# A change to a kernel

A Trainium2 kernel in raw Bass for eight cores. Each change is traced through the code before it is run; then its result is given, and at the end why.

## The inputs

The reference program's inputs, by name, type and shape, before any split over the cores:

~~~text
L0_attn_x: float32 [8, 2048, 1024]
L0_attn_time_decay: float32 [1024]
L0_attn_time_first: float32 [1024]
L0_attn_time_mix_k: float32 [1, 1, 1024]
L0_attn_time_mix_v: float32 [1, 1, 1024]
L0_attn_time_mix_r: float32 [1, 1, 1024]
L0_attn_W_k: float32 [1024, 1024]
L0_attn_W_v: float32 [1024, 1024]
L0_attn_W_r: float32 [1024, 1024]
L0_attn_W_o: float32 [1024, 1024]
L0_ffn_wqkv: float32 [2, 1024, 1536]
L0_ffn_q_scale: float32 [2, 64]
L0_ffn_k_scale: float32 [2, 64]
L0_ffn_wo: float32 [2, 512, 1024]
L0_ffn_ln_g: float32 [2, 1024]
L0_ffn_ln_b: float32 [2, 1024]
L0_ffn_w1: float32 [2, 1024, 5460]
L0_ffn_b1: float32 [2, 5460]
L0_ffn_w2: float32 [2, 2730, 1024]
L0_ffn_b2: float32 [2, 1024]
~~~

## The kernel

This version passes the check below. Parts that the changes do not touch are left out, as marked.

~~~python
import math
import numpy as np
from contextlib import ExitStack
import concourse.bass as bass
import concourse.mybir as mybir
from concourse.bass_utils import run_bass_kernel_spmd
F32 = mybir.dt.float32
BF16 = mybir.dt.bfloat16
AF = mybir.ActivationFunctionType
ALU = mybir.AluOpType
AX = mybir.AxisListType
T = 2048
# ... lines 13 to 24 left out
NT = T // 128
NPS = 4 * NF
NEG = -1.0e30
RING = 8
# ... lines 29 to 73 left out
        self.sem = sem
# ... lines 75 to 77 left out
    def tick(self, *name):
        self.n += 1
        if name:
            self.table[name] = self.n
        return 1
    def at(self, *name):
        return self.table.get(name, 1) if self.dry else self.table[name]
# ... lines 85 to 91 left out
def build(nc):
# ... lines 93 to 115 left out
    with es:
        sem = lambda nm: es.enter_context(nc.semaphore(nm))
        pe_done, dve_done, act_done, pool_done = (
            Done(sem("pe_done")), Done(sem("dve_done")),
            Done(sem("act_done")), Done(sem("pool_done")))
# ... lines 121 to 130 left out
        yt_in = [[sem(f"yt{l}{k}_in") for k in range(4)] for l in range(2)]
# ... lines 132 to 197 left out
        class Attn:
            def __init__(self, l):
# ... lines 200 to 205 left out
                self.KR = asb("KR", [128, 4, RING, 128], BF16)
                self.VR = asb("VR", [128, RING, 512], BF16)
# ... lines 208 to 211 left out
                self.QKB = asb("QKB", [128, 2, 1024], BF16)
                self.PRB = asb("PRB", [128, 2, 2, 640], BF16)
                self.PTB = asb("PTB", [128, 2, 2, 640], BF16)
                self.OTK = asb("OTK", [128, 2, 512], BF16)
                self.OF = asb("OF", [128, 2, 4, 128], BF16)
                self.YT = asb("YT", [128, 4, D], BF16)
                self.HQ = asb("HQ", [128, 2, CH, 128], BF16)
                self.RT = asb("RT", [128, 2, 4, 256], F32)
                self.QKS = asb("QKS", [128, 256], F32)
                self.SS = asb("SS", [128, 2, 16], F32)
                self.RN = asb("RN", [128, 4, 16], F32)
                self.MX = asb("MX", [128, 2, 2], F32)
                self.NB = asb("NB", [128, 2, 2], F32)
                self.SM = asb("SM", [128, 2, 8], F32)
                self.RC = asb("RC", [128, 2, 8], F32)
                self.YR = asb("YR", [128, 3, D], F32)
                self.PS = pa.enter_context(
                    nc.psum_tensor(f"psa_l{l}", [128, 4096], F32))
                pa.close()
            def bank(self, b):
                return self.PS[:, 512 * b:512 * b + 512]
            def slot(self, hp):
                return 1536 if hp == 3 else 0
            def score(self, hp):
                return self.PS[:, self.slot(hp):self.slot(hp) + 1280]
            def spare(self, hp):
                o = self.slot(hp) + 1280
                return self.PS[:, o:o + 256].bitcast(BF16)
            def qkv(self, n, i):
                return self.bank(i if n == 0 else 3 + i)
# ... lines 242 to 248 stand in the diff
                return self.bank(7)
        class Ffn:
            def __init__(self, l):
                pb = ExitStack()
                bsb = lambda nm, shp, dty: pb.enter_context(
                    nc.sbuf_tensor(nm + f"_l{l}", shp, dty))
                self.W1G = [None] * 6
                for g in (4, 5, 0, 1, 2, 3):
                    self.W1G[g] = bsb(f"W1G{g}", [128, CH, 1024 if g < 5 else 512], BF16)
                self.W2P = bsb("W2P", [128, NJ, 1024], BF16)
                self.HACT = bsb("HACT", [128, NJ, FT], BF16)
                self.HB = bsb("HB", [128, CH, FT], BF16)
                self.ZN = bsb("ZN", [128, 4, D], BF16)
                self.YL = bsb("YL", [128, 2, D], F32)
                self.YS = bsb("YS", [128, 3, D], F32)
                self.B2 = bsb("B2B", [128, D], F32)
                self.GE = bsb("GE", [128, 2, FT], BF16)
                self.X1 = bsb("X1T", [128, 2, D], BF16)
                self.BS = bsb("BS", [128, 4, 12], F32)
                self.MV = bsb("MV", [128, 4, 4], F32)
                ps = lambda nm, w, dty: pb.enter_context(
                    nc.psum_tensor(f"{nm}_l{l}", [128, w], dty))
                self.BA = [ps(f"ba{i}", 512, F32) for i in range(2)]
                self.BG = [ps(f"bg{i}", 512, F32) for i in range(2)]
                self.BY = [ps(f"by{i}", 512, F32) for i in range(2)]
                self.TP = [ps(f"tp{i}", 1024, BF16) for i in range(2)]
                pb.close()
        A, F = [], []
        for l in range(2):
            A.append(Attn(l))
# ... lines 279 to 295 left out
        for t_ in range(NT):
            ROT[rot_t(t_)] = ("ht", t_)
# ... lines 298 to 317 left out
        def out_pe(pe, g):
# ... lines 319 to 324 left out
            for half in range(2):
                for kc in range(CH):
                    i = pe.matmul(PO[:, 512 * half:512 * half + 512],
                                  WKVR[:, bb % 2, kc, tc * 128:tc * 128 + 128],
                                  WO[:, kc, 512 * half:512 * half + 512],
                                  start=(kc == 0), stop=(kc == CH - 1))
                i.then_inc(pe_done.sem, pe_done.tick("o", g, half))
# ... lines 332 to 346 left out
                    if p == 0:
                        pe.wait_ge(dve_done.sem, dve_done.at("mix", 1, b))
                    if b == 0 and p % 2 == 0:
                        pe.wait_ge(wv_in[p // 2], 16)
                    for j in range(2):
                        rot_free_pe(pe, rot_v(ps, j))
                        gemm_pe(pe, rot(rot_v(ps, j)), WV, XV, 2 * p + j, "v", ps, j)
                    if p == 0:
                        pe.wait_ge(dve_done.sem, dve_done.at("mix", 2, b))
                    if b == 0 and p % 2 == 0:
                        pe.wait_ge(wr_in[p // 2], 16)
                    for j in range(2):
                        rot_free_pe(pe, rot_r(ps, j))
                        gemm_pe(pe, rot(rot_r(ps, j)), WR, XR, 2 * p + j, "r", ps, j)
                    if ps + 5 < NT:
                        tr_pe(pe, ps + 5)
                if 0 <= ps - 5 < NT:
                    out_pe(pe, ps - 5)
        def window(n):
            ch = []
            for kk in range(5):
                c = n - 4 + kk
                if c < 0:
                    continue
                mask = "maskA" if kk == 0 else "maskB" if kk == 4 else None
                ch.append((c % RING, mask))
            return ch
# ... lines 374 to 390 stand in the diff
                elif n > 2:
                    pe.wait_ge(act_done.sem, act_done.at("ex", l, n - 3, 3, 1))
            for kc in range(CH):
                i = pe.matmul(R.qkv(n, w), R.HQ[:, n % 2, kc, :],
                              R.WQKV[:, kc, 512 * w:512 * w + 512],
                              start=(kc == 0), stop=(kc == CH - 1))
            i.then_inc(pe_done.sem, pe_done.tick("g" + "qkv"[w], l, n))
        def qk_tr(pe, dst, src):
            for c in range(4):
                i = pe.transpose(dst[:, c * 128:c * 128 + 128],
                                 src[:, c * 128:c * 128 + 128], cbf("ident"))
            return i
        def score_pe(pe, l, n, hp):
            R = A[l]
            S = R.score(hp)
            ch = window(n)
            if hp == 0:
                pe.wait_ge(act_done.sem, act_done.at("kr", l, n))
# ... lines 409 to 434 stand in the diff
            for h in range(2):
                i0 = 0
                while i0 < len(ch):
                    i1 = i0 + 1
                    while (i1 < len(ch) and ch[i1][0] == ch[i1 - 1][0] + 1
                           and (640 * h + 128 * i1) % 512):
                        i1 += 1
                    c0, c1 = 640 * h + 128 * i0, 640 * h + 128 * i1
                    masked = [m for m in range(i0, i1) if ch[m][1]]
                    i = pe.matmul(S[:, c0:c1], R.QZ[:, h, hp, n % 3, :],
                                  R.KR[:, hp, ch[i0][0]:ch[i0][0] + i1 - i0, :],
                                  start=True, stop=not masked)
                    for m in masked:
                        cm = 640 * h + 128 * m
                        i = pe.matmul(S[:, cm:cm + 128], cbf("ident"), cbf(ch[m][1]),
                                      start=False, stop=m == masked[-1])
                    i0 = i1
            i.then_inc(pe_done.sem, pe_done.tick("s", l, n, hp))
        def ptr_pe(pe, l, n, hp, h):
            R = A[l]
            nk = len(window(n))
            u = 4 * n + hp
            pe.wait_ge(act_done.sem, act_done.at("ex", l, n, hp, h))
            if h:
                pe.wait_ge(act_done.sem, act_done.at("pt", l, n, hp, 0))
            elif u:
                pe.wait_ge(dve_done.sem, dve_done.at("pt", l, (u - 1) // 4, (u - 1) % 4, 1))
                if hp == 1 and n:
                    pe.wait_ge(act_done.sem, act_done.at("of", l, n - 1))
            for kk in range(nk):
                i = pe.transpose(R.ptr()[:, kk * 128:kk * 128 + 128],
                                 R.PRB[:, u % 2, h, kk * 128:kk * 128 + 128],
                                 cbf("ident"))
            i.then_inc(pe_done.sem, pe_done.tick("tp", l, n, hp, h))
        def pv_pe(pe, l, n, hp):
            R = A[l]
            ch = window(n)
            if hp == 0:
# ... lines 473 to 479 stand in the diff
                else:
                    pe.wait_ge(dve_done.sem, dve_done.at("pt", l, n, hp, 1))
                hh = 2 * hp + h
                for kk in range(len(ch)):
                    i = pe.matmul(R.o()[:, hh * 64:hh * 64 + 64],
                                  R.PTB[:, hp % 2, h, kk * 128:kk * 128 + 128],
                                  R.VR[:, ch[kk][0], hh * 64:hh * 64 + 64],
                                  start=(kk == 0), stop=(kk == len(ch) - 1))
            i.then_inc(pe_done.sem, pe_done.tick("pv", l, n, hp))
        def ot_pe(pe, l, n):
            R = A[l]
            pe.wait_ge(dve_done.sem, dve_done.at("on", l, n))
            pe.wait_ge(dve_done.sem, dve_done.at("pt", l, n + 1, 0, 1) if n + 1 < NT
# ... lines 493 to 498 stand in the diff
                pe.wait_ge(act_done.sem, act_done.at("of", l, n))
                if n + 3 < NT:
                    pe.wait_ge(dve_done.sem, dve_done.at("t2", l, n + 3, 1))
                    pe.wait_ge(act_done.sem, act_done.at("sq", l, n + 3, 0))
                else:
                    pe.wait_ge(act_done.sem, act_done.at("ex", l, n if n + 1 == NT else n, 3, 1))
            for kc in range(4):
                i = pe.matmul(R.wo(half), R.OF[:, n % 2, kc, :],
                              R.WOF[:, kc, half * 512:half * 512 + 512],
                              start=(kc == 0), stop=(kc == 3))
            i.then_inc(pe_done.sem, pe_done.tick("wo", l, n, half))
        def attn_pe(pe, l):
            R = A[l]
            for n in range(3):
                hq_pe(pe, l, n)
            pe.wait_ge(wa_in[l], 32)
            for n in range(2):
                for w in range(3):
                    qkv_pe(pe, l, n, w)
            pe.wait_ge(pool_done.sem, pool_done.at("qb", l, 0))
            qk_tr(pe, R.ptr()[:, 0:512], R.QKB[:, 0, 0:512])
            pe.wait_ge(dve_done.sem, dve_done.at("kb", l, 0))
            qk_tr(pe, R.ptr()[:, 512:1024], R.QKB[:, 0, 512:1024]
                  ).then_inc(pe_done.sem, pe_done.tick("qkt", l, 0))
            score_pe(pe, l, 0, 0)
            for n in range(NT):
                ahead = n + 2 < NT
                if ahead:
                    qkv_pe(pe, l, n + 2, 0)
                if n:
                    pv_pe(pe, l, n - 1, 3)
                ptr_pe(pe, l, n, 0, 0)
                ptr_pe(pe, l, n, 0, 1)
                score_pe(pe, l, n, 1)
                if ahead:
                    qkv_pe(pe, l, n + 2, 1)
                if n:
                    ot_pe(pe, l, n - 1)
                if ahead:
                    qkv_pe(pe, l, n + 2, 2)
                pv_pe(pe, l, n, 0)
# ... lines 540 to 551 stand in the diff
                ptr_pe(pe, l, n, 2, 1)
                if n + 1 < NT:
                    score_pe(pe, l, n + 1, 0)
                ptr_pe(pe, l, n, 3, 0)
                pv_pe(pe, l, n, 2)
                ptr_pe(pe, l, n, 3, 1)
            pv_pe(pe, l, NT - 1, 3)
            ot_pe(pe, l, NT - 1)
            wo_pe(pe, l, NT - 1, 0)
            wo_pe(pe, l, NT - 1, 1)
        def zt_pe(pe, l, fb, p):
            R = F[l]
            pe.wait_ge(dve_done.sem, dve_done.at("zn", l, fb, 2 * p + 1))
            for half in range(2):
                if fb or p:
                    pe.wait_ge(dve_done.sem,
                               dve_done.at("hb", l, fb if p else fb - 1, 1 - p, half))
                for tt in range(2):
                    for cc in range(4):
                        c = half * 4 + cc
                        i = pe.transpose(
                            R.TP[half][:, cc * 256 + tt * 128:cc * 256 + tt * 128 + 128],
                            R.ZN[:, 2 * p + tt, c * 128:c * 128 + 128], cbf("ident"))
                i.then_inc(pe_done.sem, pe_done.tick("zt", l, fb, p, half))
        def ffn_pe(pe, l):
            R = F[l]
            zt_pe(pe, l, 0, 0)
            zt_pe(pe, l, 0, 1)
            for fb in range(NF):
                pe.wait_ge(dve_done.sem, dve_done.at("hb", l, fb, 1, 1))
                for j in range(NJ):
# ... lines 583 to 589 left out
                    for bank, s_ in ((R.BG[jp], 2 * j + 1), (R.BA[jp], 2 * j)):
                        for kc in range(CH):
                            i = pe.matmul(bank[:],
# ... lines 593 to 600 left out
                for tc in range(4):
                    for half in range(2):
                        first = tc == 0 and half == 0
# ... lines 604 to 607 left out
                        elif fb or tc:
                            pe.wait_ge(dve_done.sem,
                                       dve_done.at("ys", l, fb, tc - 1, half) if tc
                                       else dve_done.at("ys", l, fb - 1, 3, 1))
                        for j in range(NJ):
                            if first and j >= NJ - 2:
                                pe.wait_ge(dve_done.sem, dve_done.at("hact", l, fb, j))
                            i = pe.matmul(R.BY[half][:],
                                          R.HACT[:, j, tc * 128:tc * 128 + 128],
                                          R.W2P[:, j, half * 512:half * 512 + 512],
                                          start=(j == 0), stop=(j == NJ - 1))
                        i.then_inc(pe_done.sem, pe_done.tick("w2", l, fb, tc, half))
# ... lines 620 to 656 left out
        def dx_v(v, b):
            v.wait_ge(act_done.sem, act_done.at("ht", 4 * b + 3))
# ... lines 659 to 774 left out
                p = ps % 4
                g = ps - 6
                if ps < NPS:
                    decay_v(v, ps)
                if 0 <= g < NT:
                    ln2_v(v, g)
                if 1 <= ps <= NPS:
                    wkv_v(v, ps - 1)
                if ps + 6 < NT:
                    ln1_v(v, ps + 6)
                last = p == 3 and ps + 1 < NPS
                if last:
                    dx_v(v, ps // 4 + 1)
                if 0 <= g < NT and not last:
                    z_v(v, g)
                if ps < NPS:
                    state_v(v, ps)
                if last:
                    mix_v(v, 0, ps // 4 + 1)
                    if 0 <= g < NT:
                        z_v(v, g)
                    mix_v(v, 1, ps // 4 + 1)
                    mix_v(v, 2, ps // 4 + 1)
        def hq_v(v, l, n):
            R = A[l]
            v.wait_ge(pe_done.sem, pe_done.at("ht", l, n))
            if n >= 2:
# ... lines 802 to 808 stand in the diff
            qk = R.qkv(n, w).rearrange("p (h d) -> p h d", h=8)
            t1 = R.T1[:, p, 512 * w:512 * w + 512].rearrange("p (h d) -> p h d", h=8)
            t2 = R.T2[:, p, 512 * w:512 * w + 512].rearrange("p (h d) -> p h d", h=8)
            rt = R.RT[:, n // 4 % 2, n % 4, :].rearrange("p (s w d) -> p s w d", s=2, w=2)
            v.wait_ge(pe_done.sem, pe_done.at("g" + "qkv"[w], l, n))
            if w == 0:
                v.wait_ge(pool_done.sem, pool_done.at("rt", l, n // 4))
                if n >= 2:
                    v.wait_ge(pool_done.sem, pool_done.at("ka", l, n - 2))
                    v.wait_ge(dve_done.sem, dve_done.at("kb", l, n - 2))
            v.wait_ge(act_done.sem, act_done.at("sq", l, n, w))
            v.tensor_tensor(t1, qk, rt[:, 0, w].unsqueeze(1).to_broadcast([128, 8, 64]),
                            ALU.mult).then_inc(dve_done.sem, dve_done.tick())
            v.tensor_tensor(t2[:, :, 0:32], qk[:, :, 32:64],
                            rt[:, 1, w, 0:32].unsqueeze(1).to_broadcast([128, 8, 32]),
                            ALU.mult).then_inc(dve_done.sem, dve_done.tick())
            v.tensor_tensor(t2[:, :, 32:64], qk[:, :, 0:32],
                            rt[:, 1, w, 32:64].unsqueeze(1).to_broadcast([128, 8, 32]),
                            ALU.mult).then_inc(dve_done.sem, dve_done.tick("t2", l, n, w))
        def ss_v(v, l, n):
            R = A[l]
            v.wait_ge(act_done.sem, act_done.at("sq", l, n, 1))
            if n >= 2:
                v.wait_ge(act_done.sem, act_done.at("rn", l, n - 2))
            v.reduce_sum(R.SS[:, n % 2, :], R.SQ[:].rearrange("p (h d) -> p h d", h=16),
                         axis=AX.X).then_inc(dve_done.sem, dve_done.tick("sr", l, n))
            v.wait_ge(dve_done.sem, dve_done.at("sr", l, n))
            v.tensor_scalar_max(R.SS[:, n % 2, :], R.SS[:, n % 2, :], 1e-24
                                ).then_inc(dve_done.sem, dve_done.tick("ss", l, n))
        def kb_v(v, l, n):
            R = A[l]
# ... lines 840 to 847 stand in the diff
                            ALU.mult
                            ).then_inc(dve_done.sem, dve_done.tick("kb", l, n))
        def max_v(v, l, n, hp):
            R = A[l]
            u = 4 * n + hp
            nk = 128 * len(window(n))
            v.wait_ge(pe_done.sem, pe_done.at("s", l, n, hp))
            if u >= 2:
                v.wait_ge(act_done.sem, act_done.at("ex", l, (u - 2) // 4, (u - 2) % 4, 1))
                v.wait_ge(dve_done.sem, dve_done.at("nb", l, (u - 2) // 4, (u - 2) % 4))
            v.reduce_max(R.MX[:, u % 2, :],
                         R.score(hp).rearrange("p (h k) -> p h k", h=2)[:, :, 0:nk],
                         axis=AX.X, negate=True
                         ).then_inc(dve_done.sem, dve_done.tick("mx", l, n, hp))
            v.wait_ge(dve_done.sem, dve_done.at("mx", l, n, hp))
            v.tensor_tensor(R.NB[:, u % 2, :], R.MX[:, u % 2, :],
                            R.RN[:, n % 4, 2 * hp:2 * hp + 2], ALU.mult
                            ).then_inc(dve_done.sem, dve_done.tick("nb", l, n, hp))
        def pt_v(v, l, n, hp):
            R = A[l]
            nk = 128 * len(window(n))
            u = 4 * n + hp
            v.wait_ge(pe_done.sem, pe_done.at("tp", l, n, hp, 1))
            if u >= 2:
                v.wait_ge(pe_done.sem, pe_done.at("pv", l, (u - 2) // 4, (u - 2) % 4))
            v.tensor_copy(R.PTB[:, u % 2, 1, 0:nk], R.ptr()[:, 0:nk]
                          ).then_inc(dve_done.sem, dve_done.tick("pt", l, n, hp, 1))
        def on_v(v, l, n):
            R = A[l]
            v.wait_ge(act_done.sem, act_done.at("ex", l, n, 3, 1))
# ... lines 878 to 884 left out
                            R.o().rearrange("p (h d) -> p h d", h=8),
                            R.RC[:, n % 2, :].unsqueeze(2).to_broadcast([128, 8, 64]),
                            ALU.mult
                            ).then_inc(dve_done.sem, dve_done.tick("on", l, n))
        def ya_v(v, l, n, half):
            R = A[l]
            if half == 0:
                v.wait_ge(yr_in[l][n % 3], 16 * (n // 3 + 1))
            v.wait_ge(pe_done.sem, pe_done.at("wo", l, n, half))
            yr = R.YR[:, n % 3, half * 512:half * 512 + 512]
            v.tensor_tensor(yr, yr, R.wo(half), ALU.add
                            ).then_inc(dve_done.sem, dve_done.tick("ya", l, n, half))
        def attn_v(v, l):
            for n in range(3):
                hq_v(v, l, n)
                if n < 2:
                    rope_v(v, l, n, 0)
                    rope_v(v, l, n, 1)
                    ss_v(v, l, n)
            kb_v(v, l, 0)
            kb_v(v, l, 1)
            max_v(v, l, 0, 0)
            for n in range(NT):
                ahead = n + 2 < NT
                if n:
                    on_v(v, l, n - 1)
                pt_v(v, l, n, 0)
# ... lines 912 to 927 stand in the diff
                    ss_v(v, l, n + 2)
                if n + 1 < NT:
                    max_v(v, l, n + 1, 0)
                pt_v(v, l, n, 3)
                if ahead:
                    kb_v(v, l, n + 2)
            on_v(v, l, NT - 1)
            ya_v(v, l, NT - 1, 0)
            ya_v(v, l, NT - 1, 1)
        def lnstat_v(v, R, src, k, *name):
            for h in range(2):
                v.wait_ge(dve_done.sem, dve_done.n)
                v.bn_stats(R.BS[:, k, 6 * h:6 * h + 6], src[:, 512 * h:512 * h + 512]
                           ).then_inc(dve_done.sem, dve_done.tick())
            v.wait_ge(dve_done.sem, dve_done.n)
            v.bn_aggr(R.MV[:, k, 0:2], R.BS[:, k, :]
                      ).then_inc(dve_done.sem, dve_done.tick(*name))
        def zs_v(v, l, fb, p):
            R = F[l]
            for k in range(2):
                v.wait_ge(yl_in[l][k], 32 * (2 * fb + p + 1))
                lnstat_v(v, R, R.YL[:, k, :], k, "zv", l, fb, 2 * p + k)
        def zn_v(v, l, fb, p):
            R = F[l]
            v.wait_ge(act_done.sem, act_done.at("zr", l, fb, p))
            if fb:
                v.wait_ge(pe_done.sem, pe_done.at("zt", l, fb - 1, p, 1))
# ... lines 955 to 961 left out
        def hb_v(v, l, fb, p):
            R = F[l]
            for half in range(2):
                v.wait_ge(pe_done.sem, pe_done.at("zt", l, fb, p, half))
                for cc in range(4):
                    c = half * 4 + cc
                    v.wait_ge(dve_done.sem, dve_done.n)
                    v.tensor_scalar(R.HB[:, c, p * 256:p * 256 + 256],
                                    R.TP[half][:, cc * 256:cc * 256 + 256],
                                    smw(f"lng{l}")[:, c:c + 1],
                                    smw(f"lnb{l}")[:, c:c + 1], ALU.mult, ALU.add
                                    ).then_inc(dve_done.sem,
                                               dve_done.tick("hb", l, fb, p, half))
        def ffn_v(v, l):
# ... lines 976 to 981 left out
            for fb in range(NF):
# ... lines 983 to 996 left out
                for tc in range(4):
                    n = 4 * fb + tc
                    for half in range(2):
                        v.wait_ge(pe_done.sem, pe_done.at("w2", l, fb, tc, half))
                        v.wait_ge(pool_done.sem, pool_done.at("yb2", l, n))
                        v.wait_ge(dve_done.sem, dve_done.n)
                        ys = R.YS[:, n % 3, half * 512:half * 512 + 512]
                        v.tensor_tensor(ys, ys, R.BY[half][:], ALU.add
                                        ).then_inc(dve_done.sem,
                                                   dve_done.tick("ys", l, fb, tc, half))
# ... lines 1007 to 1034 left out
        def ht_s(s, t):
# ... lines 1036 to 1040 left out
            s.activation(H[:, b % 2, :, 2 + tc * 128:2 + tc * 128 + 128],
                         rot(rot_t(t)).bitcast(BF16).rearrange("p (c n) -> p c n", c=CH),
                         AF.Copy).then_inc(act_done.sem, act_done.tick("ht", t))
        def sc_s(s, m, b):
# ... lines 1045 to 1047 left out
            for c in range(CH):
                s.wait_ge(dve_done.sem, dve_done.at("dx", b, c // 4))
                s.activation(X[:, c, :], DX[:, c, :], AF.Copy, scale=TM[:, m, c:c + 1]
                             ).then_inc(act_done.sem, act_done.tick("sc", m, b))
        def vr_s(s, ps):
# ... lines 1053 to 1055 left out
            for j in range(2):
                s.wait_ge(pe_done.sem, pe_done.at("v", ps, j))
                s.activation(VT[:, k, j, :], rot(rot_v(ps, j)), AF.Copy
# ... lines 1059 to 1131 left out
                    y0_s(s, g)
                if ps < NPS:
                    rq_s(s, ps)
                if last:
                    if 0 <= g < NT:
                        y0_s(s, g)
                    sc_s(s, 1, ps // 4 + 1)
                    sc_s(s, 2, ps // 4 + 1)
        def sq_s(s, l, n, w):
            R = A[l]
            s.wait_ge(pe_done.sem, pe_done.at("g" + "qkv"[w], l, n))
            if n and w == 0:
                s.wait_ge(dve_done.sem, dve_done.at("sr", l, n - 1))
            s.activation(R.SQ[:, 512 * w:512 * w + 512], R.qkv(n, w), AF.Square
                         ).then_inc(act_done.sem, act_done.tick("sq", l, n, w))
        def vr_s2(s, l, n):
            R = A[l]
            s.wait_ge(pe_done.sem, pe_done.at("gv", l, n))
            s.activation(R.VR[:, n % RING, :], R.qkv(n, 2), AF.Copy
                         ).then_inc(act_done.sem, act_done.tick("vr", l, n))
        def rn_s(s, l, n):
            R = A[l]
            s.wait_ge(dve_done.sem, dve_done.at("ss", l, n))
            if n >= 4:
                s.wait_ge(dve_done.sem, dve_done.at("nb", l, n - 4, 3))
            s.activation(R.RN[:, n % 4, :], R.SS[:, n % 2, :], AF.Ln
                         ).then_inc(act_done.sem, act_done.tick("ln", l, n))
# ... lines 1159 to 1187 stand in the diff
            u = 4 * n + hp
            nk = 128 * len(window(n))
            S = R.score(hp)
            if h == 0:
                s.wait_ge(dve_done.sem, dve_done.at("nb", l, n, hp))
                if u >= 2:
                    s.wait_ge(pe_done.sem, pe_done.at("tp", l, (u - 2) // 4, (u - 2) % 4, 1))
                if n >= 2 and hp == 0:
                    s.wait_ge(dve_done.sem, dve_done.at("rc", l, n - 2))
            s.activation(R.PRB[:, u % 2, h, 0:nk], S[:, 640 * h:640 * h + nk],
                         AF.Exp, bias=R.NB[:, u % 2, h:h + 1],
                         scale=R.RN[:, n % 4, 2 * hp + h:2 * hp + h + 1],
                         accum_out=R.SM[:, n % 2, 2 * hp + h:2 * hp + h + 1]
                         ).then_inc(act_done.sem, act_done.tick("ex", l, n, hp, h))
        def pt_s(s, l, n, hp):
            R = A[l]
            nk = 128 * len(window(n))
            u = 4 * n + hp
            s.wait_ge(pe_done.sem, pe_done.at("tp", l, n, hp, 0))
            if u >= 2:
                s.wait_ge(pe_done.sem, pe_done.at("pv", l, (u - 2) // 4, (u - 2) % 4))
            s.activation(R.PTB[:, u % 2, 0, 0:nk], R.ptr()[:, 0:nk], AF.Copy
                         ).then_inc(act_done.sem, act_done.tick("pt", l, n, hp, 0))
        def of_s(s, l, n):
            R = A[l]
            s.wait_ge(pe_done.sem, pe_done.at("ot", l, n))
            if n >= 2:
                s.wait_ge(pe_done.sem, pe_done.at("wo", l, n - 2, 1))
            s.activation(R.OF[:, n % 2, :, :],
                         R.ptr()[:, 0:512].rearrange("p (c n) -> p c n", c=4), AF.Copy
                         ).then_inc(act_done.sem, act_done.tick("of", l, n))
        def attn_s(s, l):
            for n in range(2):
                sq_s(s, l, n, 0)
                sq_s(s, l, n, 1)
                vr_s2(s, l, n)
                rn_s(s, l, n)
            qz_s(s, l, 0)
            kr_s(s, l, 0)
            for n in range(NT):
                ahead = n + 2 < NT
                ex_s(s, l, n, 0, 0)
                ex_s(s, l, n, 0, 1)
                pt_s(s, l, n, 0)
                if ahead:
                    sq_s(s, l, n + 2, 0)
                    sq_s(s, l, n + 2, 1)
                if n:
                    of_s(s, l, n - 1)
                ex_s(s, l, n, 1, 0)
# ... lines 1238 to 1250 stand in the diff
                if ahead:
                    rn_s(s, l, n + 2)
                pt_s(s, l, n, 3)
            of_s(s, l, NT - 1)
        def rstd_s(s, R, k, w, ready, *name):
            s.wait_ge(dve_done.sem, ready)
            s.wait_ge(act_done.sem, act_done.n)
            s.activation(R.MV[:, k:k + w, 2:3], R.MV[:, k:k + w, 1:2], AF.Ln,
                         bias=smw("eps")).then_inc(act_done.sem, act_done.tick())
            s.wait_ge(act_done.sem, act_done.n)
            s.activation(R.MV[:, k:k + w, 2:3], R.MV[:, k:k + w, 2:3], AF.Exp,
                         scale=-0.5).then_inc(act_done.sem, act_done.tick(*name))
        def ffn_s(s, l):
            R = F[l]
            for p in range(2):
                rstd_s(s, R, 0, 2, dve_done.at("zv", l, 0, 2 * p + 1), "zr", l, 0, p)
            for fb in range(NF):
                for j in range(NJ):
                    jp = j % 2
                    s.wait_ge(pe_done.sem, pe_done.at("w1g", l, fb, j))
                    if fb or j >= 2:
                        s.wait_ge(dve_done.sem,
                                  dve_done.at("hact", l, fb, j - 2) if j >= 2
                                  else dve_done.at("hact", l, fb - 1, NJ - 2 + j))
                    s.wait_ge(act_done.sem, act_done.n)
                    s.activation(R.GE[:, jp, :], R.BG[jp][:], AF.Gelu,
                                 bias=smw(f"b1i{l}")[:, 2 * j + 1:2 * j + 2]
# ... lines 1278 to 1320 left out
        def front_g(g):
            g.dma_start(out=CBF[:], in_=cstbf_h[:, 0:ncres]).then_inc(cbf_in, 16)
            for h in range(2):
                for W, src, done in ((WK, wkT_h, wk_in), (WV, wvT_h, wv_in),
                                     (WR, wrT_h, wr_in)):
                    g.dma_start(out=W[:, :, 512 * h:512 * h + 512],
                                in_=src.rearrange("(c p) o -> p c o", p=128)
# ... lines 1328 to 1339 left out
            for ps in range(NPS + 6):
# ... lines 1341 to 1345 left out
                if ps % 4 == 2 and ps + 2 < NPS:
                    b = ps // 4 + 1
                    g.wait_ge(act_done.sem, act_done.at("ht", 4 * b - 1))
                    if b >= 2:
                        g.wait_ge(dve_done.sem, dve_done.at("dx", b - 2, 1))
                    g.tensor_copy(H[:, b % 2, :, 1:2], H[:, 1 - b % 2, :, FT + 1:FT + 2]
                                  ).then_inc(pool_done.sem, pool_done.tick("hc", b))
                if ps + 6 < NT:
                    n1_g(g, ps + 6)
                if 0 <= q < NT:
                    negmean_g(g, MV3[:, q % 2, :], act_done.at("r3", q), "n3", q)
                if ps < NPS:
                    carry2_g(g, ps)
        def wait_stores(e, sems, n):
            for k in range(len(sems)):
                uses = (n - k + len(sems) - 1) // len(sems)
                if uses > 0:
                    e.wait_ge(sems[k], 16 * uses)
        def wof_g(g, l):
            g.dma_start(out=A[l].WOF[:], in_=wof_h[l].rearrange("(kc p) o -> p kc o", p=128)
                        ).then_inc(wa_in[l], 16)
        def wa_g(g, l):
            g.dma_start(out=A[l].WQKV[:], in_=wqkv_h[l].rearrange("(c p) o -> p c o", p=128)
                        ).then_inc(wa_in[l], 16)
            if l == 0:
                wof_g(g, 0)
        def yt_g(g, l, n):
# ... lines 1373 to 1379 stand in the diff
                        ).then_inc(yt_in[l][n % 4], 16)
        def rt_g(g, l, fb):
            R = A[l]
            g.wait_ge(rot_in[l][fb % 2], 16 * (fb // 2 + 1))
            if fb == 0:
                g.wait_ge(qks_in[l], 16)
            rt = R.RT[:, fb % 2, :, :]
            g.tensor_tensor(rt, rt, R.QKS[:].unsqueeze(1).to_broadcast([128, 4, 256]),
                            ALU.mult
                            ).then_inc(pool_done.sem, pool_done.tick("rt", l, fb))
        def qkb_g(g, l, n):
            R = A[l]
# ... lines 1392 to 1399 stand in the diff
            g.tensor_tensor(R.T1[:, p, 512:1024], R.T1[:, p, 512:1024],
                            R.T2[:, p, 512:1024], ALU.add
                            ).then_inc(pool_done.sem, pool_done.tick("ka", l, n))
        def attn_g(g, l):
            R = A[l]
            if l == 0:
                wait_stores(g, x1_out, NT)
                wait_stores(g, y0_out, NT)
                wa_g(g, 0)
                g.wait_ge(zero_out, 32)
            else:
                g.wait_ge(pe_done.sem, pe_done.at("w2", 0, NF - 1, 3, 1))
                wait_stores(g, yf_out[0], 4 * NF)
                wof_g(g, 1)
            for n in range(4):
                yt_g(g, l, n)
            for h in range(2):
                g.memset(R.QZ[64 - 64 * h:128 - 64 * h, h, :, :, :], 0.0
                         ).then_inc(pool_done.sem, pool_done.tick("qz", l, h))
                g.wait_ge(pool_done.sem, pool_done.at("qz", l, h))
            rt_g(g, l, 0)
            qkb_g(g, l, 0)
            qkb_g(g, l, 1)
            for n in range(4, 7):
                yt_g(g, l, n)
            for n in range(NT):
                if n % 4 == 1 and n + 4 < NT:
# ... lines 1427 to 1507 left out
        def yr_y(y, l, n):
            if n >= 3:
                y.wait_ge(ya_out[l][n % 3], 16 * (n // 3))
            y.dma_start(out=A[l].YR[:, n % 3, :],
                        in_=ya_h[1 + n * 128:1 + n * 128 + 128, :]
                        ).then_inc(yr_in[l][n % 3], 16)
        def rt_y(y, l, fb):
            if fb >= 2:
                y.wait_ge(dve_done.sem, dve_done.at("t2", l, 4 * fb - 5, 1))
            y.dma_start(out=A[l].RT[:, fb % 2, :, :],
# ... lines 1518 to 1520 left out
        def attn_y(y, l):
            R = A[l]
# ... lines 1523 to 1714 left out
~~~

## The check

Each version is built for the chip and then run in the instruction-level simulator with its race detector on. The run must end, and the outputs must be finite and agree with the reference within bounds. A version can fail by a data race, a semaphore race, a deadlock, NaN or inf, wrong values, a read of memory that it has not written, or a refusal by the build. The simulator fills memory that was never written with NaN and refuses most reads of bytes that still belong to an earlier tile. The race detector takes semaphore waits and drains, with what follows from them, as order. Queue order serves between TensorE's matmuls and transposes, except in the row-tile case below; on another engine it does not order a compute instruction's write after an earlier compute instruction's read, whatever the distance. It also counts as data races, when nothing orders them, two engines on one PSUM bank and 32-partition quadrant, reads included; two matmuls from different row tiles of one tiling mode into one bank and quadrant; and two Pool instructions in which different Q7 cores both read or both write the same 16 partitions, the cores being counted from each operand's start partition. A wait on an engine's compute instruction covers its earlier compute instructions. Most reads of SBUF or PSUM bytes last written under another tensor's name are refused, padding included.

## Change 1, to the kernel above

~~~diff
--- before.py
+++ after.py
@@ -242,7 +242,9 @@
             def wo(self, half):
                 return self.bank(3 + half)
             def hqt(self, n):
-                return self.bank((2, 5, 7)[n] if n < 3 else 5).bitcast(BF16)
+                return self.bank((2, 5, 7)[n]).bitcast(BF16)
+            def qkt(self):
+                return self.bank(5).bitcast(BF16)
             def ptr(self):
                 return self.bank(6).bitcast(BF16)
             def o(self):
@@ -374,17 +376,18 @@
         def hq_pe(pe, l, n):
             R = A[l]
             pe.wait_ge(yt_in[l][n % 4], 32 * (n // 4 + 1))
-            if n >= 3:
-                pe.wait_ge(act_done.sem, act_done.at("vr", l, n - 1))
-                pe.wait_ge(dve_done.sem, dve_done.at("hq", l, n - 1))
             for c in range(CH):
                 i = pe.transpose(R.hqt(n)[:, c * 128:c * 128 + 128],
                                  R.YT[:, n % 4, c * 128:c * 128 + 128], cbf("ident"))
             i.then_inc(pe_done.sem, pe_done.tick("ht", l, n))
+        def hq_half(pe, l, n, half):
+            R = A[l]
+            pe.wait_ge(yt_in[l][n % 4], 32 * (n // 4 + 1))
+            qk_tr(pe, R.spare(1 + half), R.YT[:, n % 4, 512 * half:512 * half + 512])
         def qkv_pe(pe, l, n, w):
             R = A[l]
             if w == 0:
-                pe.wait_ge(dve_done.sem, dve_done.at("hq", l, n))
+                pe.wait_ge(dve_done.sem, dve_done.at("hq", l, n, 1))
                 if n == 2:
                     pe.wait_ge(dve_done.sem, dve_done.at("t2", l, 1, 1))
                     pe.wait_ge(act_done.sem, act_done.at("sq", l, 1, 0))
@@ -409,26 +412,26 @@
                 pe.wait_ge(act_done.sem, act_done.at("qz", l, n))
                 if n:
                     pe.wait_ge(act_done.sem, act_done.at("ex", l, n - 1, 2, 1))
+                    if n + 2 < NT:
+                        pe.wait_ge(dve_done.sem, dve_done.at("hq", l, n + 2, 1))
                 else:
                     pe.wait_ge(dve_done.sem, dve_done.at("t2", l, 0, 1))
                     pe.wait_ge(act_done.sem, act_done.at("sq", l, 0, 0))
                     pe.wait_ge(pool_done.sem, pool_done.at("qz", l, 1))
             elif hp == 1:
                 pe.wait_ge(act_done.sem, act_done.at("ex", l, n, 0, 1))
-                if n + 1 < NT:
-                    pe.wait_ge(dve_done.sem, dve_done.at("kb", l, n + 1))
-                    qk_tr(pe, R.spare(1), R.QKB[:, (n + 1) % 2, 512:1024])
+                if n + 3 < NT:
+                    hq_half(pe, l, n + 3, 0)
             elif hp == 2:
                 pe.wait_ge(act_done.sem, act_done.at("ex", l, n, 1, 1))
-                if n + 1 < NT:
-                    pe.wait_ge(act_done.sem, act_done.at("kr", l, n + 1))
-                    pe.wait_ge(pool_done.sem, pool_done.at("qb", l, n + 1))
-                    qk_tr(pe, R.spare(2), R.QKB[:, (n + 1) % 2, 0:512])
+                if n + 3 < NT:
+                    pe.wait_ge(dve_done.sem, dve_done.at("hq", l, n + 3, 0))
+                    hq_half(pe, l, n + 3, 1)
             else:
                 if n:
                     pe.wait_ge(dve_done.sem, dve_done.at("ya", l, n - 1, 1))
-                if n + 3 < NT:
-                    pe.wait_ge(dve_done.sem, dve_done.at("hq", l, n + 3))
+                if n + 1 < NT:
+                    pe.wait_ge(act_done.sem, act_done.at("kr", l, n + 1))
                 if n == 0:
                     pe.wait_ge(dve_done.sem, dve_done.at("t2", l, 2, 1))
                     pe.wait_ge(act_done.sem, act_done.at("vr", l, 2))
@@ -473,7 +476,7 @@
                 if n:
                     pe.wait_ge(dve_done.sem, dve_done.at("on", l, n - 1))
                 else:
-                    pe.wait_ge(dve_done.sem, dve_done.at("hq", l, 2))
+                    pe.wait_ge(dve_done.sem, dve_done.at("hq", l, 2, 1))
             for h in range(2):
                 if h == 0:
                     pe.wait_ge(act_done.sem, act_done.at("pt", l, n, hp, 0))
@@ -493,6 +496,17 @@
                        else dve_done.at("pt", l, n, 3, 1))
             qk_tr(pe, R.ptr()[:, 0:512], R.OTK[:, n % 2, :]
                   ).then_inc(pe_done.sem, pe_done.tick("ot", l, n))
+        def qkt_pe(pe, l, n):
+            R = A[l]
+            if n + 1 < NT:
+                pe.wait_ge(act_done.sem, act_done.at("vr", l, n + 1))
+            else:
+                pe.wait_ge(act_done.sem, act_done.at("ex", l, n - 2, 3, 1))
+            pe.wait_ge(pool_done.sem, pool_done.at("qb", l, n))
+            qk_tr(pe, R.qkt()[:, 0:512], R.QKB[:, n % 2, 0:512])
+            pe.wait_ge(dve_done.sem, dve_done.at("kb", l, n))
+            qk_tr(pe, R.qkt()[:, 512:1024], R.QKB[:, n % 2, 512:1024]
+                  ).then_inc(pe_done.sem, pe_done.tick("qkt", l, n))
         def wo_pe(pe, l, n, half):
             R = A[l]
             if half == 0:
@@ -540,12 +554,12 @@
                 ptr_pe(pe, l, n, 1, 0)
                 if n:
                     wo_pe(pe, l, n - 1, 0)
+                if n + 1 < NT:
+                    qkt_pe(pe, l, n + 1)
                 score_pe(pe, l, n, 2)
                 ptr_pe(pe, l, n, 1, 1)
                 if n:
                     wo_pe(pe, l, n - 1, 1)
-                if n + 3 < NT:
-                    hq_pe(pe, l, n + 3)
                 score_pe(pe, l, n, 3)
                 ptr_pe(pe, l, n, 2, 0)
                 pv_pe(pe, l, n, 1)
@@ -802,7 +816,13 @@
                 v.wait_ge(pe_done.sem, pe_done.at("gv", l, n - 2))
             v.tensor_copy(R.HQ[:, n % 2, :, :],
                           R.hqt(n).rearrange("p (c n) -> p c n", c=8)
-                          ).then_inc(dve_done.sem, dve_done.tick("hq", l, n))
+                          ).then_inc(dve_done.sem, dve_done.tick("hq", l, n, 1))
+        def hqh_v(v, l, n, half):
+            R = A[l]
+            v.wait_ge(pe_done.sem, pe_done.at("s", l, n - 3, 1 + half))
+            v.tensor_copy(R.HQ[:, n % 2, 4 * half:4 * half + 4, :],
+                          R.spare(1 + half).rearrange("p (c n) -> p c n", c=4)
+                          ).then_inc(dve_done.sem, dve_done.tick("hq", l, n, half))
         def rope_v(v, l, n, w):
             R = A[l]
             p = n % 2
@@ -840,8 +860,7 @@
             v.wait_ge(pool_done.sem, pool_done.at("ka", l, n))
             v.wait_ge(act_done.sem, act_done.at("rn", l, n))
             if n >= 2:
-                v.wait_ge(pe_done.sem, pe_done.at("s", l, n - 3, 1) if n >= 3
-                          else pe_done.at("qkt", l, 0))
+                v.wait_ge(pe_done.sem, pe_done.at("qkt", l, n - 2))
             v.tensor_tensor(R.QKB[:, n % 2, 512:1024].rearrange("p (h d) -> p h d", h=8),
                             R.T1[:, n % 2, 512:1024].rearrange("p (h d) -> p h d", h=8),
                             R.RN[:, n % 4, 8:16].unsqueeze(2).to_broadcast([128, 8, 64]),
@@ -912,16 +931,18 @@
                 if ahead:
                     rope_v(v, l, n + 2, 0)
                 max_v(v, l, n, 1)
+                if n + 3 < NT:
+                    hqh_v(v, l, n + 3, 0)
                 if ahead:
                     rope_v(v, l, n + 2, 1)
                 if n:
                     ya_v(v, l, n - 1, 0)
                 max_v(v, l, n, 2)
+                if n + 3 < NT:
+                    hqh_v(v, l, n + 3, 1)
                 pt_v(v, l, n, 1)
                 if n:
                     ya_v(v, l, n - 1, 1)
-                if n + 3 < NT:
-                    hq_v(v, l, n + 3)
                 max_v(v, l, n, 3)
                 pt_v(v, l, n, 2)
                 if ahead:
@@ -1159,29 +1180,20 @@
             s.wait_ge(act_done.sem, act_done.at("ln", l, n))
             s.activation(R.RN[:, n % 4, :], R.RN[:, n % 4, :], AF.Exp, scale=-0.5
                          ).then_inc(act_done.sem, act_done.tick("rn", l, n))
+        def qk_src(l, n, o):
+            src = (A[l].qkt() if n else A[l].ptr())[:, o:o + 512]
+            return src.rearrange("p (c n) -> p c n", c=4)
         def qz_s(s, l, n):
             R = A[l]
-            if n:
-                s.wait_ge(dve_done.sem, dve_done.at("nb", l, n - 1, 2))
-                src = R.spare(2)
-            else:
-                s.wait_ge(pe_done.sem, pe_done.at("qkt", l, 0))
-                src = R.ptr()[:, 0:512]
-            src = src.rearrange("p (c n) -> p c n", c=4)
+            s.wait_ge(pe_done.sem, pe_done.at("qkt", l, n))
             for h in range(2):
                 s.activation(R.QZ[64 * h:64 * h + 64, h, :, n % 3, :],
-                             src[64 * h:64 * h + 64], AF.Copy
+                             qk_src(l, n, 0)[64 * h:64 * h + 64], AF.Copy
                              ).then_inc(act_done.sem, act_done.tick("qz", l, n))
         def kr_s(s, l, n):
             R = A[l]
-            if n:
-                s.wait_ge(dve_done.sem, dve_done.at("nb", l, n - 1, 1))
-                src = R.spare(1)
-            else:
-                s.wait_ge(pe_done.sem, pe_done.at("qkt", l, 0))
-                src = R.ptr()[:, 512:1024]
-            s.activation(R.KR[:, :, n % RING, :],
-                         src.rearrange("p (c n) -> p c n", c=4), AF.Copy
+            s.wait_ge(pe_done.sem, pe_done.at("qkt", l, n))
+            s.activation(R.KR[:, :, n % RING, :], qk_src(l, n, 512), AF.Copy
                          ).then_inc(act_done.sem, act_done.tick("kr", l, n))
         def ex_s(s, l, n, hp, h):
             R = A[l]
@@ -1238,13 +1250,12 @@
                 if ahead:
                     vr_s2(s, l, n + 2)
                 ex_s(s, l, n, 1, 1)
+                pt_s(s, l, n, 1)
                 if n + 1 < NT:
+                    qz_s(s, l, n + 1)
                     kr_s(s, l, n + 1)
-                pt_s(s, l, n, 1)
                 ex_s(s, l, n, 2, 0)
                 ex_s(s, l, n, 2, 1)
-                if n + 1 < NT:
-                    qz_s(s, l, n + 1)
                 pt_s(s, l, n, 2)
                 ex_s(s, l, n, 3, 0)
                 ex_s(s, l, n, 3, 1)
@@ -1373,7 +1384,8 @@
             R = A[l]
             r0 = n * 128
             if n >= 4:
-                g.wait_ge(pe_done.sem, pe_done.at("ht", l, n - 4))
+                g.wait_ge(pe_done.sem, pe_done.at("s", l, n - 7, 2) if n >= 7
+                          else pe_done.at("ht", l, n - 4))
             g.dma_start(out=R.YT[:, n % 4, 0:512], in_=ya_h[r0 + 1:r0 + 129, 0:512]
                         ).then_inc(yt_in[l][n % 4], 16)
             g.dma_start(out=R.YT[:, n % 4, 512:1024], in_=ya_h[r0:r0 + 128, 512:1024]
@@ -1392,8 +1404,7 @@
             p = n % 2
             g.wait_ge(dve_done.sem, dve_done.at("t2", l, n, 0))
             if n >= 2:
-                g.wait_ge(pe_done.sem, pe_done.at("s", l, n - 3, 2) if n >= 3
-                          else pe_done.at("qkt", l, 0))
+                g.wait_ge(pe_done.sem, pe_done.at("qkt", l, n - 2))
             g.tensor_tensor(R.QKB[:, p, 0:512], R.T1[:, p, 0:512], R.T2[:, p, 0:512],
                             ALU.add).then_inc(pool_done.sem, pool_done.tick("qb", l, n))
             g.wait_ge(dve_done.sem, dve_done.at("t2", l, n, 1))
~~~

### Trace

1. Hunks in order.
 - `hqt` keeps banks 2, 5, 7 for n<3 only; new `qkt()` is bank 5 as 1024 bf16.
 - `hq_pe` loses its n>=3 waits; `hq_half` transposes half of YT[n%4] into `spare(1+half)`; `qkv_pe` waits "hq",…,1.
 - `score_pe`: hp 0 also waits hq(n+2,1); hp 1 and 2 transpose hq halves instead of K and Q; hp 3 waits kr(n+1) instead of hq(n+3).
 - `pv_pe`: the hq name changes.
 - `qkt_pe`: Q and K of QKB[n%2] go into bank 5, tick "qkt".
 - `attn_pe`: qkt_pe(n+1) is added before score(n,2); hq_pe(n+3) is removed.
 - `hq_v` is renamed; `hqh_v` copies `spare` to half of HQ[n%2] on VectorE.
 - `kb_v` waits qkt(n-2).
 - `attn_v`: hqh_v comes after max_v 1 and after max_v 2.
 - `qz_s`, `kr_s` read bank 5 after qkt; `attn_s` moves both before ex(n,2,0).
 - `yt_g` waits s(n-7,2); `qkb_g` waits qkt(n-2).

2. Geometry. PS has 4096 fp32, so 8 banks of 512. For hp 0, 1, 2 the slot is 0: scores cover columns 0..1279 (banks 0, 1 and the first half of bank 2), and `spare` covers 1280..1535, the second half of bank 2. For hp 3 the scores cover 1536..2815, banks 3, 4 and half of 5. For n>=1, `qkv(n,i)` is bank 3+i. `spare` as bf16 holds 512 elements, which fits four 128-wide transposes. `qkt()` fits eight. Each copy's source and destination agree: [128,4,128].

3. Does anything overwrite HQ too early? hqh_v(n+3,0) writes HQ[(n+3)%2], last read by qkv(n+1,0..2). It waits s(n,1). On PE, qkv(n+1,2) was issued in trip n-1, before score(n,1), and matmuls complete in program order. With n=3: HQ slot 0, reader qkv(4,*), earlier than s(3,1). The half-1 write waits on s(n,2), later still. qkv(n+2,0) waits hq(n+2,1), which covers half 0, an earlier VectorE instruction. This closes.

4. Is bank 5 free for qkt_pe(n+1)? Its previous contents are the V output of qkv(n+2,2), read by vr_s2(n+2). The call with argument n+1 waits `act_done.at("vr", l, n + 1)` in the callee's own n, which is vr(n+2) in trip terms. For argument 15 the bank last held score(13,3), and ex(13,3,1) is the wait. Afterwards score(n,3) waits kr(n+1), which comes after both qz writes on ScalarE. Then qkv(n+3,0) waits ex(n,3,1) before bank 5 is written again. Bank 5 closes. In trip 0, hqt(1) and V of 1 in that bank are followed by vr(2), also later on ScalarE.

5. Does the new order deadlock? Trip n=3: PE issues score(3,1), qkv(5,1), ot(2), qkv(5,2), pv(3,0), ptr(3,1,0), wo(2,0), qkt(4), score(3,2). qkt(4) needs vr(5), which ScalarE reaches after ex(3,1,0); that needs nb(3,1), from score(3,1), already issued. It also needs kb(4) from the end of VectorE trip 2. qb(4) is on Pool, whose loop is mostly left out; its own new wait is qkt(2), from trip 1. ScalarE's pt(3,1) waits tp(3,1,0), issued before qkt(4). score(3,2) needs ex(3,1,1) and hq(6,0), both reachable from s(3,1). No cycle appears.

6. QKB and YT reuse. kb_v(n) and qkb_g(n) rewrite QKB[n%2] after qkt(n-2), its only PE reader. yt_g(7) rewrites YT[3] after s(0,2), and the second hq_half(3) precedes that tick on PE. yt_g(4..6) rewrite slots 0..2 after ht(0..2). These close.

7. PE against readers of bank 2. hq_half(n+3,0) is issued after ex(n,0,1) and, through score(n,0), after hq(n+2,1). hq_half(n+3,1) is issued after ex(n,1,1) and hq(n+3,0). score(n+1,0) waits ex(n,2,1) and hq(n+3,1). The transposes precede the score matmuls of their call, so clearing the bank's bits breaks no open accumulation group. PE is ordered against both reading engines.

8. VectorE against ScalarE on bank 2. Formerly the spare half was read by kr_s and qz_s on ScalarE, the engine that also reads the scores in ex_s. The new reader is VectorE: `v.tensor_copy(R.HQ[...], R.spare(1 + half)...)`. ex_s reads `S[:, 640 * h:640 * h + nk]`. Which trips touch bank 2 (columns 1024 and up)? For h=1:
 - n=0: nk=128, 640..767, no.
 - n=2: nk=384, 640..1023, no.
 - n=3: nk=512, 640..1151, yes.
 - n=4..12: nk=640, 640..1279, yes.
 hqh_v runs for n+3<16, so n=3..12 have both accesses. All 128 partitions are involved, hence every quadrant.

9. Does anything order hqh_v(6,0) and ex(3,1,1)? The copy waits only `pe_done.at("s", l, n - 3, 1 + half)` = s(3,1), and its VectorE position is after max_v(3,1). Nothing there waits for ex(3,1,1).
 In the other direction, `ex_s` waits only in `if h == 0`, for nb(3,1), which VectorE posts before hqh_v. Its other waits there are tp of two units earlier and, for hp 0, rc(n-2).
 Between ex(3,1,0) and ex(3,1,1) stands vr_s2(5), which waits gv(5). Could gv(5) carry the copy's completion? PE instructions up to qkv(5,2) wait on ex(3,0,1), on(2) and pt(3,0,1); VectorE does on(2) and pt(3,0,1) before max_v(3,1). The first PE wait on hq(6,0) is inside score(3,2), after qkv(5,2). So no path exists. ScalarE's earlier sq(5,0), sq(5,1) and of(2) wait on PE work also preceding score(3,2), and on sr(4), from VectorE trip 2. The pair is unordered.

10. Are two reads a fault? The Trainium skill's PSUM page says two engines on one bank and quadrant at once raise a collision, reads against reads included, even on disjoint columns. The check counts exactly that pair. The `rope_v` line waiting for `sq` of the same bank shows the ordering such readers need.

11. The second half is the same. hqh_v(6,1) waits s(3,2) and follows max_v(3,2); ex(3,2,1) waits through h=0 on nb(3,2) and on tp(3,0,1), issued before score(3,2). qz(4) and kr(4) precede ex(3,2,0), and their qkt(4) is issued before score(3,2). pt_s(3,2) comes after ex(3,2,1). This is another unordered pair on bank 2.

12. Weighing: buffer reuse, the PE waits and progress all hold in the printed lines. The fault is VectorE's copy out of `spare` beside ScalarE's exp of the same bank, first at n=3 in layer 0 and repeated through n=12. No semaphore separates them on any schedule. The forecast is a reported data race by PSUM bank conflict, ahead of any effect on values.

Verdict before the run: it fails with a data race (chance of passing: 4 in 100).

### Result

The version failed with a data race.

~~~text
PsumBankConflict: PSUM bank conflict (core 0): Activation READ(psa_l0) and the earlier DVE READ(psa_l0) both use PSUM bank 2, partitions 0-31, and nothing orders them: the earlier instruction is DVE instruction #609 and engine Activation is only synchronized with DVE instructions through #608.
Prior Instruction I-14005 : DVE TensorCopy out=[dt.bfloat16@HQ_l0_set:[[2048, 128], [1, 512]]] in=[dt.bfloat16@psa_l0_set+2560:[[8192, 128], [1, 512]]]  update:S[dve_done]++1
Current Instruction I-18850 : ACT Activation out=[dt.bfloat16@PRB_l0_set+1920:[[2560, 128], [1, 512]], dt.float32@SM_l0_set+11:[[16, 128], [1, 1]]] in=[dt.float32@psa_l0_set+640:[[4096, 128], [1, 512]], dt.float32@NB_l0_set+3:[[4, 128], [1, 1]], dt.float32@RN_l0_set+51:[[64, 128], [1, 1]], 0] func=ActivationFunctionType.Exp  update:S[act_done]++1
~~~

## Trying a fix

Steps 8 to 11 found this fault. The DVE TensorCopy at psa_l0+2560 (bf16) is `hqh_v`, half 0; the Activation at psa_l0+640 is `ex_s`, h=1, 512 wide, n=3, hp=1. A repair must order both halves' copies against those reads.

~~~diff
--- before.py
+++ after.py
@@ -821,4 +821,5 @@
             R = A[l]
             v.wait_ge(pe_done.sem, pe_done.at("s", l, n - 3, 1 + half))
+            v.wait_ge(act_done.sem, act_done.at("ex", l, n - 3, 1 + half, 1))
             v.tensor_copy(R.HQ[:, n % 2, 4 * half:4 * half + 4, :],
                           R.spare(1 + half).rearrange("p (c n) -> p c n", c=4)
~~~

Each copy now follows the exp of its own unit; the next exp on bank 2 waits for an "nb" posted after the copy. The new risk is deadlock. ex(n,1,1) needs gv(n+2), whose VectorE inputs precede the first copy. ex(n,2,1) needs qkt(n+1), hence t2(n+2,1) through wo(n-1,0), also before the second copy. Neither closes a cycle. A hidden second fault in the bank 5 or Pool changes is the remaining doubt. Chance of passing: 90 in 100.

The patched version passed the check.

The run confirms that the added wait clears the conflict without a deadlock in the simulator (the patched version was not run on a chip). It cures the fault for both halves, which share the line; no run tested half 1 alone. The overlap of each copy with its unit's h=1 exp is given up, and later VectorE work queues behind the wait. For n=0 to 2 that exp stays below bank 2, so there the wait is more order than needed.

## Why change 1 failed

The deciding rule stands in the check and on the Trainium skill's PSUM page: two engines that access one bank and quadrant at the same time collide, reads included, even at disjoint columns, so a semaphore must order them. Before the change, `kr_s` and `qz_s` read the spare half on ScalarE, the engine of the exp. By that page, overlapping reads on a chip raise `PSUM_COLLISION` and mostly return wrong data. A chip run is harmed whenever they overlap (not run).

The trace in hindsight. Steps 8 and 9 decided it, and both hold: step 8 found bank 2 shared from nk=512 at n=3, and step 9 showed that no wait joins the two reads. One detail of step 2 is false: the two `QZ` copies are [64,4,128] on each side and the copy of `hq_v` is [128,8,128], not [128,4,128], though their shapes agree too. Step 1 is wrong that `hq_v` is renamed: the function keeps its name, and only its tick changes, to "hq", l, n, 1.

The hp 2 pair of step 11 is not in the message. By the printed lines it is a second instance, and the patched version orders it with the same added line. The absence of a cycle in step 5 rested partly on the Pool loop, most of which is left out. The patched version, which keeps that order and adds one wait, ended without deadlock in the simulator.

To carry over. When a read of a PSUM region moves to another engine, list every access by another engine, read or write, to the whole bank and quadrant, disjoint columns included, and look for an order between each pair, by one wait or by a chain of waits. A wait covers just what came up to the tick it names: here the wait for "nb" under `if h == 0` names a tick before the copy, so it orders neither exp against it.
